# A change to a kernel

A Trainium2 kernel in raw Bass. Each change is traced through the code before it is run; then its result is given, and at the end why.

## The inputs

From the reference program:

~~~python
kernel_name = 'mk_recurrent_d1_jaxref_r2_1e5ea2'
~~~

The reference program's inputs, by name, type and shape:

~~~text
L0_attn_x: float32 [16, 1024, 512]
L0_attn_W_el: float32 [512, 24]
L0_attn_b_el: float32 [24]
L0_attn_W_le: float32 [24, 512]
L0_attn_b_le: float32 [512]
L0_ffn_router_w: float32 [8, 512]
L0_ffn_expert_weights: float32 [8, 512, 512]
~~~

## The kernel

This version passes the check below. Parts that the changes do not touch are left out, as marked.

~~~python
import math
from contextlib import ExitStack
import numpy as np
import concourse.bass as bass
from concourse import mybir
F32 = mybir.dt.float32
F16 = mybir.dt.float16
I32 = mybir.dt.int32
BF16 = mybir.dt.bfloat16
ALU = mybir.AluOpType
ACT = mybir.ActivationFunctionType
AXX = mybir.AxisListType.X
RMAX = bass.bass_isa.ReduceOp.max
P = 128
HALVES = 2
GOLAY_N, GOLAY_R = 24, 12
# ... lines 17 to 21 left out
GT = 4
U = 4
BLOCKS = (2, 4, 8, 16, 32)
def fourier_constants(E):
    H = E // 2
# ... lines 27 to 37 left out
    C = E // P
# ... lines 39 to 47 left out
    for head in (0, *range(NE - 1, 1, -1)):
        path += [(head, b) for b in range(1, NE if head == 0 else head)]
    return path
def routing_constants(NE, cap, TB):
    path = pair_path(NE)
    head, partner = np.asarray(path).T
# ... lines 54 to 62 left out
    same = np.concatenate([ramp, key, head, partner, region, carry, np.arange(P)])
    return np.concatenate([np.broadcast_to(same, (P, same.size)), lane, P * lane, own, not_before], axis=1)
def build(nc, x_in, W_el, b_el, W_le, b_le, router_w, experts, consts, out):
    B, S, E = x_in.shape
    NE = experts.shape[0]
    N = B * S
    T = N // P
    C = E // P
    H = E // 2
    CH = H // P
    Q = H // 2
    TB = U * GT
    R = T // TB
    assert R == NE and Q == P
    NL = NE + GOLAY_N
# ... lines 78 to 80 left out
    NX = NQ
    NT = NX + T
    assert NX % U == 0 and T % U == 0 and T == P
    XR = NX // U
# ... lines 85 to 90 stand in the diff
    info_dram = nc.dram_tensor("token_info", (N, INFO_W), F32, kind="Internal").ap()
    info_tiles = info_dram.rearrange("(t p) w -> p t w", p=P)
    pair_tokens = nc.dram_tensor("pair_tokens", (TROWS, P), I32, kind="Internal").ap()
    pair_slots = pair_tokens.rearrange("r (c o) -> (r c) o", o=1)
    extra_dram = nc.dram_tensor("extra_sums", (NX, P, E), F32, kind="Internal").ap()
    ctx = ExitStack()
    with ctx:
        def sb(name, shape, dt=F32):
            return ctx.enter_context(nc.sbuf_tensor(name, shape, dt))
        def sem(name):
            return ctx.enter_context(nc.semaphore(name))
        w_hi = sb("w_hi", [P, NE, C, E], F16)
        w_lo = sb("w_lo", [P, NE, C, E], F16)
        arena = sb("arena", [P, 12288])
        xbuf = sb("xbuf", [P, U, GT, E])
        xT4 = sb("xT4", [P, 2, C, GT * P])
        CW = NE + 4 * NQ + NQ * TB + P + 2 + NQ + P
        cst = sb("cst", [P, C * H + 2 * C + len(BLOCKS) + CW])
        cq_hi = sb("cq_hi", [P, 2, Q], F16)
        cq_lo = sb("cq_lo", [P, 2, Q], F16)
        c_hi = sb("c_hi", [P, CH, H], F16)
        c_lo = sb("c_lo", [P, CH, H], F16)
        wle3 = sb("wle3", [96, E], BF16)
        ident = sb("ident", [P, P])
        ident_b = sb("ident_b", [P, P], BF16)
        ident_h = sb("ident_h", [P, P], F16)
        wcat = sb("wcat", [P, C, P])
        avg = sb("avg", [P, P])
        norm2 = sb("norm2", [P, NE])
# ... lines 120 to 123 left out
        bel = sb("bel", [P, GOLAY_N])
# ... lines 125 to 141 left out
        tok = sb("tok", [P, 2, TB], I32)
# ... lines 143 to 163 left out
        psum = ctx.enter_context(nc.psum_tensor("banks", [P, 8, 512], F32))
# ... lines 165 to 172 left out
        key_c, first_c, second_c, region_c = (cst[:, o + NQ * i:o + NQ * (i + 1)] for i in range(4))
        o += 4 * NQ
        carry_c = cst[:, o:o + NQ * TB]
        o += NQ * TB
        iota_c = cst[:, o:o + P]
        o += P
        lane_c, base_c, own_c = cst[:, o:o + 1], cst[:, o + 1:o + 2], cst[:, o + 2:o + 2 + NQ]
        o += 2 + NQ
        nbefore_c = cst[:, o:o + P]
        diff = arena[:, 0:NE * CH * E].rearrange("p (s c e) -> p s c e", s=NE, c=CH)
        raw = arena[:, NE * CH * E:NE * CH * E + LH * C * E].rearrange("p (s c e) -> p s c e", s=LH, c=C)
        quart = w_lo[:, :, :, :].rearrange("p s c e -> p (s c e)").bitcast(F32).rearrange("p (s c e) -> p s c e", s=NE, c=CH)
        scr = w_hi[:, :, :, :].rearrange("p s c e -> p (s c e)").bitcast(F32)
        x01 = scr[:, 0:1024]
        junk = scr[:, 1024:2048]
        tabf = scr[:, 2048:3072].rearrange("p (c h) -> p c h", c=C)
        cf = scr[:, 3072:4096].rearrange("p (s k h) -> p s k h", s=2, k=CH)
        welraw = scr[:, 4096:4096 + C * GOLAY_N].rearrange("p (c n) -> p c n", c=C)
        welpm = scr[:, 4224:4224 + C * GOLAY_N].rearrange("p (c n) -> p c n", c=C)
        msb = scr[:, 4352:4352 + C * GOLAY_N].rearrange("p (c n) -> p c n", c=C)
        rtr = scr[0:NE, 4608:4608 + E]
        wle = scr[0:96, 5120:5120 + E]
        wlpm = scr[0:96, 5632:5632 + E]
        wlh = scr[0:96, 6144:6144 + E // 2].bitcast(BF16)
# ... lines 197 to 202 stand in the diff
        (m1, m2, mx1, mx2, zs, d2, e2, p1, p2, den, w1, w2, nlow, nhigh, fix, kmax, kmin,
         slotf) = (rsm[:, i] for i in range(18))
        oh12, ux12 = rsc[:, 2:4], rsc[:, 6:8]
        p12, w12 = (rsm[:, i:i + 2] for i in (7, 10))
        tokTf = latT[:, 0, 0:2 * P].rearrange("p (h t) -> p h t", h=2)
        to_tile = latT[:, 1, 0:2 * NT].rearrange("p (h t) -> p h t", h=2)
        onehot = xT4[:, :, :, :].rearrange("p b c n -> p (b c n)")[:, 0:T * 2 * NE].rearrange(
# ... lines 210 to 217 left out
        yp2 = raw2[:, :, H:E]
# ... lines 219 to 235 left out
            at += m
        v["st"] = v["st"].rearrange("p (r k) -> p r k", r=2)
        v["mv"] = v["mv"].rearrange("p (r k) -> p r k", r=2)
        def sems(names):
# ... lines 240 to 245 stand in the diff
        far_stored = sem("far_stored")
        c_mm, c_copied, c_lo_ready, m_mm, wel_ready, m_copied, rt_mm, wcat_raw, wmean_mm, wcat_ready, wle_ready = sems(
            "c_mm c_copied c_lo_ready m_mm wel_ready m_copied rt_mm wcat_raw wmean_mm wcat_ready wle_ready")
        norm_ready, norm_red, norm_root, wsc_ready, wpm_ready, whi_ready, wsum_ready, wlo_ready = sems(
            "norm_ready norm_red norm_root wsc_ready wpm_ready whi_ready wsum_ready wlo_ready")
        sort_init, iota_ready = sems("sort_init iota_ready")
        t1_done, t1_copied, mm1_done, latT_copied, back_done, lat_copied = sems(
            "t1_done t1_copied mm1_done latT_copied back_done lat_copied")
        stats_ready, aggr_ready, var_ready, sd_ready, newton, rstd_ready = sems(
            "stats_ready aggr_ready var_ready sd_ready newton rstd_ready")
        route_a, route_c, route_d, dx_ready, exp_ready, corr_ready, bits_copied = sems(
            "route_a route_c route_d dx_ready exp_ready corr_ready bits_copied")
# ... lines 258 to 264 stand in the diff
        ld_x2 = [sem(f"ld_x2_{i}") for i in range(U)]
        ld_e = [sem(f"ld_e{i}") for i in range(U)]
        stored = [sem(f"stored{i}") for i in range(2)]
        extra_stored = [sem(f"extra_stored{i}") for i in range(2)]
        inf_init, gidx_ready, sidx_ready, raw_ready, uv_ready, hi_ready, split_ready = sems(
            "inf_init gidx_ready sidx_ready raw_ready uv_ready hi_ready split_ready")
        coef_mul, coef_sum, coef_ready, x_done, x_scaled, acc_init, acc_ready = sems("coef_mul coef_sum coef_ready x_done x_scaled acc_init acc_ready")
        turned = [sem(f"turned{i}") for i in range(2)]
        uvT_done, hl_ready = sems("uvT_done hl_ready")
        split_seen, bits_seen, y_seen, sum_seen = sems("split_seen bits_seen y_seen sum_seen")
        bits_in, pad_ready, e_done, t_ready, z_ready, g_ready, y_done, y_copied, s_ready, sg_ready, o_ready = sems(
            "bits_in pad_ready e_done t_ready z_ready g_ready y_done y_copied s_ready sg_ready o_ready")
        yp_ready = sem("yp_ready")
        TURN = (0, 1, 3, 5)
        block = ctx.enter_context(nc.Block())
        def after(eng, s, v):
            if isinstance(v, int) and v <= 0:
                return
            eng.wait_ge(s, v)
        def rounds(eng, count, step, head=1):
            for i in range(head):
                for k in range(U):
                    step(i, k)
            with eng.Fori(head, count - 1) as i:
                for k in range(U):
# ... lines 290 to 295 stand in the diff
            with eng.Fori(XR + 1, MR - 1) as i:
                for k in range(U):
                    step(i, k)
            for k in range(U):
                step(MR - 1, k, last=True)
        def first_main(i):
            return isinstance(i, int) and i == XR
        def extra(i):
            return isinstance(i, int) and i < XR
# ... lines 305 to 308 left out
        def parts_free(eng, i, k):
            if extra(i) or (first_main(i) and k < 2):
                after(eng, uvT_done, i * U + k - 3)
            else:
                eng.wait_ge(turned[k % 2], turns_before(i, k))
        def at(i, k, ahead):
            return i + (k + ahead) // U, (k + ahead) % U
        def later_than_first(i):
# ... lines 317 to 331 stand in the diff
                sp.dma_start(xbuf[:, k], x_tiles[:, bass.ds((i * U + k) * GT, GT), :]).then_inc(ld_x[k], 16)
            def load_expert(e):
# ... lines 334 to 355 stand in the diff
                m, b = (i - XR) * U + k, k % 2
                sp.wait_ge(split_ready, i * U + k + 1)
                sp.sem_inc(split_seen, 1)
                sp.wait_ge(bits_in, m + 1)
                sp.sem_inc(bits_seen, 1)
                if first_main(i) and k < 2:
                    sp.wait_ge(x_done, NX - 4 + k + 1)
                else:
                    sp.wait_ge(y_done, m - 1)
                sp.sem_inc(y_seen, 1)
                sp.dma_start_transpose(facing[b], parts[b]).then_inc(turned[b], 16)
            def extra_sum(i, k):
                m = (i - XR) * U + k
                if not first_main(i):
                    sp.wait_ge(t_ready, m - U + 1)
                    sp.sem_inc(sum_seen, 1)
                which = sp.value_load(tile_exp[0:1, 2, bass.ds(m, 1)], min_val=0, max_val=NX - 1)
                sp.dma_start(ebuf[:, k], extra_dram[bass.ds(which, 1)].rearrange("o p e -> p (o e)")).then_inc(ld_e[k], 16)
# ... lines 374 to 377 left out
            for n in range(NX):
                if NX <= n + 3 < NX + 2:
                    turn_main(*at(n // U, n % U, 3))
                sp.wait_ge(acc_ready, n + 1)
                sp.dma_start(extra_dram[n], acc2[:, n % 2]).then_inc(extra_stored[n % 2], 16)
            sp.wait_ge(tiles_ready, 3)
            for b in range(2):
                sp.wait_ge(extra_stored[b], 16 * (NX // 2))
# ... lines 386 to 389 left out
        def _(pool):
            G = nc.gpsimd
            n = [0]
            def link(ins):
                n[0] += 1
                ins.then_inc(pch, 1)
                pool.wait_ge(pch, n[0])
            G.memset(wle, 0.0).then_inc(zeroed, 1)
            G.memset(wcat[:, :, :], 0.0).then_inc(zeroed, 1)
            G.memset(avg[:, :], 1.0 / E)
            G.memset(ones[:, :], 1.0).then_inc(ones_ready, 1)
            link(G.memset(ident[:, :], 0.0))
            G.affine_select(out=ident[:, :], in_=ident[:, :], compare_op=ALU.not_equal, fill=1.0, base=0,
                            pattern=[[-1, P]], channel_multiplier=1).then_inc(ident_ready, 1)
            pool.wait_ge(ident_ready, 1)
            G.tensor_copy(ident_b[:, :], ident[:, :])
            G.tensor_copy(ident_h[:, :], ident[:, :]).then_inc(ident_ready, 1)
            G.iota(tok[:, 1, :], pattern=[[P, TB]], base=-P * TB, channel_multiplier=1).then_inc(iota_ready, 1)
            link(G.memset(info[:, :, :], 0.0))
            G.memset(info_bits[:, :, :, GOLAY_N:GOLAY_N + 1], 1.0).then_inc(info_init, 1)
            def halves(e):
                w = raw[:, e % LH]
                pool.wait_ge(ld_w[e % LH], 16 * (e // LH + 1))
                G.tensor_tensor(diff[:, e], w[:, 0:CH], w[:, CH:C], ALU.subtract).then_inc(wdiff_ready, 1)
                pool.wait_ge(wdiff_ready, e + 1)
                pool.wait_ge(norm_ready, e + 1)
                G.tensor_tensor(w[:, 0:CH], w[:, 0:CH], w[:, CH:C], ALU.add).then_inc(wadd_ready, 1)
# ... lines 417 to 437 stand in the diff
            for h in range(2):
                pool.indirect_dma_start(out=tokT[:, h], out_offset=None, in_=pair_tokens,
                                        in_offset=bass.IndirectOffsetOnAxis(ap=trow[:, h:h + 1], axis=1)).then_inc(rows_loaded, 16)
            pool.wait_ge(info_stored, 16 * R)
            def gather(k):
                tokens = bass.IndirectOffsetOnAxis(ap=gidx[:, k:k + 1], axis=0)
                pool.indirect_dma_start(out=x2[:, k], out_offset=None, in_=x_rows, in_offset=tokens,
                                        bounds_check=N - 1, oob_is_err=False).then_inc(ld_x2[k], 16)
                pool.indirect_dma_start(out=inf2[:, k], out_offset=None, in_=info_dram, in_offset=tokens,
                                        bounds_check=N - 1, oob_is_err=False).then_inc(ld_x2[k], 16)
            def scatter_out(k):
                pool.indirect_dma_start(out=out_rows, out_offset=bass.IndirectOffsetOnAxis(ap=sidx[:, k:k + 1], axis=0),
                                        in_=o2[:, k % 2], in_offset=None,
                                        bounds_check=N - 1, oob_is_err=False).then_inc(stored[k % 2], 16)
            def extra_coef(n):
                k = n % U
                pool.wait_ge(ld_x2[k], 32 * (n // U + 1))
                after(pool, x_scaled, n - U + 1)
# ... lines 456 to 495 left out
            main_coef(XR, 1)
            main_rounds(pool, step)
            for b in range(2):
# ... lines 499 to 521 stand in the diff
                last.then_inc(c_copied, 1)
            act.wait_ge(m_mm, 1)
# ... lines 524 to 545 stand in the diff
                after(act, back_done, g - 1)
                nc.scalar.activation(latT[:, k % 2], psum[:, 2], ACT.Copy).then_inc(latT_copied, 1)
            def exps(n):
                act.wait_ge(dx_ready, n + 1)
                nc.scalar.activation(ex, dl, ACT.Exp)
                nc.scalar.activation(e2, d2, ACT.Exp).then_inc(exp_ready, 1)
            def bits_copy(n):
                act.wait_ge(corr_ready, n + 1)
                after(act, info_stored, 16 * n)
                for c in range(3):
                    last = nc.scalar.activation(info_bits[:, :, c, 0:GOLAY_N], bits.rearrange("p n t -> p t n"), ACT.Copy)
                last.then_inc(bits_copied, 1)
            def info_store(n):
# ... lines 559 to 578 stand in the diff
                if later and k == 1:
                    exps(i - 1)
                    bits_copy(i - 1)
                if k == 2:
                    act.wait_ge(var_ready, i + 1)
                    nc.scalar.activation(rt1[:, 1], rt1[:, 0], ACT.Sqrt).then_inc(sd_ready, 1)
# ... lines 585 to 596 stand in the diff
            bits_copy(R - 1)
            high(NE - 2, wscale[:, NE - 2])
            high(NE - 1, wscale[:, NE - 1])
            info_store(R - 1)
            def bits_part(i, k):
# ... lines 602 to 604 left out
                nc.scalar.activation(bits2[b], inf2[:, k, 16:64].bitcast(BF16), ACT.Copy).then_inc(bits_in, 1)
            def gather_index(i, k):
                nc.scalar.activation(gidx[:, k:k + 1], tile_tok[:, bass.ds(i * U + k, 1)], ACT.Copy).then_inc(gidx_ready, 1)
            def high_part(i, k):
# ... lines 609 to 611 left out
                nc.scalar.activation(hi4[ring(i, k)], uv2[:, b], ACT.Copy, scale=inf2[:, k, 1:2]).then_inc(hi_ready, 1)
            def turned_copy(n):
                act.wait_ge(uvT_done, n + 1)
                after(act, x_done, n - 3)
                nc.scalar.activation(hl4[n % 4], psum[:, n % 2].bitcast(F16).rearrange("p (v c n) -> p v c n", v=2, c=C),
                                     ACT.Copy).then_inc(hl_ready, 1)
            def extra_step(n):
# ... lines 619 to 630 left out
                nc.scalar.activation(t2[:, b], psum[:, 4 + k], ACT.Copy, scale=cab[:, k, 0:1]).then_inc(x_scaled, 1)
            def step(i, k, last=False):
# ... lines 633 to 638 left out
                nc.scalar.activation(ysb2[:, b, Q:E], psum[:, 2 + b, Q:E], ACT.Copy, scale=1.0 / (XS * CS)).then_inc(y_copied, 1)
# ... lines 640 to 647 left out
                nc.scalar.activation(sidx[:, k:k + 1], tile_tok[:, bass.ds(i * U + k, 1)], ACT.Copy).then_inc(sidx_ready, 1)
# ... lines 649 to 662 left out
        def _(dve):
            n = [0]
            def link(ins):
                n[0] += 1
                ins.then_inc(dch, 1)
                dve.wait_ge(dch, n[0])
# ... lines 669 to 678 left out
            dve.wait_ge(ld_x01, 16)
# ... lines 680 to 706 left out
            dve.wait_ge(ld_cst, 16)
# ... lines 708 to 727 left out
            for c in range(C):
                last = V.tensor_scalar(tabf[:, c], tab[:, c], v["q1"][:, c:c + 1], 2.0 * CS, ALU.mult, ALU.mult)
            last.then_inc(filt_ready, 1)
            dve.wait_ge(ld_small, 16 * 8)
            V.tensor_tensor(welpm[:, 0:CH], welraw[:, 0:CH], welraw[:, CH:C], ALU.add)
            V.tensor_tensor(welpm[:, CH:C], welraw[:, 0:CH], welraw[:, CH:C], ALU.subtract).then_inc(wel_ready, 1)
            V.tensor_scalar(bel[:, :], bel[:, :], -1.0, None, ALU.mult)
            V.tensor_tensor(wlr[:, 0:H], wle[:, 0:H], wle[:, H:E], ALU.add)
            link(V.tensor_tensor(wlpm[:, H:E], wle[:, 0:H], wle[:, H:E], ALU.subtract))
            V.tensor_tensor(wlpm[:, 0:Q], wlr[:, 0:Q], wlr[:, Q:H], ALU.add)
            link(V.tensor_tensor(wlpm[:, Q:H], wlr[:, 0:Q], wlr[:, Q:H], ALU.subtract))
            link(V.tensor_scalar(wlpm[:, 0:H], wlpm[:, 0:H], 0.5, None, ALU.mult))
            half = XS * CS / 2
            link(V.tensor_scalar(wlh, wlpm, half, None, ALU.mult))
            link(V.scalar_tensor_tensor(wlr, wlpm, half, wlh, ALU.mult, ALU.subtract))
# ... lines 743 to 745 left out
            V.tensor_tensor(wle3[64:96], wlr[64:96], wlm[64:96], ALU.subtract).then_inc(wle_ready, 1)
            dve.wait_ge(c_copied, 1)
            V.tensor_tensor(cqf[:, 0], cf[:, 0, 0, 0:Q], cf[:, 0, 0, Q:H], ALU.add)
            link(V.tensor_tensor(cqf[:, 1], cf[:, 0, 0, 0:Q], cf[:, 0, 0, Q:H], ALU.subtract))
# ... lines 750 to 756 stand in the diff
            dve.wait_ge(iota_ready, 1)
            link(V.tensor_copy(tokf[:, :], tok[:, 1, :]))
            dve.wait_ge(m_copied, 2)
            dve.wait_ge(zeroed, 2)
            V.tensor_tensor(wcat[:, 0:CH, NE:NL], msb[:, 0:CH], msb[:, CH:C], ALU.add)
            V.tensor_tensor(wcat[:, CH:C, NE:NL], msb[:, 0:CH], msb[:, CH:C], ALU.subtract).then_inc(wcat_raw, 1)
            dve.wait_ge(wmean_mm, 1)
            V.tensor_tensor(wcat[:, :, 0:NL], wcat[:, :, 0:NL], psum[:, 4, 0:NL].unsqueeze(1).broadcast_to([P, C, NL]),
                            ALU.subtract).then_inc(wcat_ready, 1)
# ... lines 766 to 775 left out
            def low_sums(e, scale):
                lo, hi = (t[:, bass.ds(e, 1), 0:CH].rearrange("p o c n -> p (o c) n") for t in (w_lo, w_hi))
                dve.wait_ge(whi_ready, e + 1)
                V.scalar_tensor_tensor(lo, quart[:, bass.ds(e, 1)].rearrange("p o c n -> p (o c) n"), scale[:, 1:2], hi, ALU.mult,
                                       ALU.subtract).then_inc(wsum_ready, 1)
            def low_differences(e):
                V.scalar_tensor_tensor(w_lo[:, e, CH:C], diff[:, e], wscale[:, e, 0:1], w_hi[:, e, CH:C], ALU.mult,
                                       ALU.subtract).then_inc(wlo_ready, 1)
            def stat(i, k, q):
                if q == 0:
                    dve.wait_ge(ld_x[k], 16 * (i + 1))
# ... lines 787 to 797 left out
            NONE = [None] * (U - 1) * GT
# ... lines 799 to 825 left out
            def choose(n, beside=NONE):
# ... lines 827 to 848 left out
                V.tensor_tensor(d2, m2, m1, ALU.subtract).then_inc(dx_ready, 1)
                lk(V.tensor_tensor(eq, l2, each(m2, NE), ALU.is_equal), beside[7])
                lk(V.tensor_tensor(sc, eq, along(ramp, NE), ALU.mult), beside[8])
                lk(V.tensor_reduce(mx2, over(sc), AXX, ALU.max), beside[9])
                V.tensor_tensor(oh2, sc, each(mx2, NE), ALU.is_equal)
                V.tensor_tensor(kmin, mx1, mx2, ALU.min)
                lk(V.tensor_tensor(kmax, mx1, mx2, ALU.max), beside[10])
                lk(V.scalar_tensor_tensor(kmax, kmax, float(NE), kmin, ALU.mult, ALU.add), beside[11])
                V.tensor_tensor(pairs[:, :, :], each(kmax, NQ), along(key_c, NQ), ALU.is_equal).then_inc(pairs_ready, 1)
            def weigh(n, beside=NONE):
# ... lines 859 to 861 left out
                after(dve, info_stored, 16 * n)
                V.tensor_copy(info[:, :, 0], mean4[:, :])
                V.tensor_scalar(info[:, :, 1], rstd[:, :], XS, None, ALU.mult)
                lk(V.tensor_tensor(ux12, oh12, unscale[:, :].unsqueeze(1).unsqueeze(3).broadcast_to([P, 2, NE, TB]), ALU.mult),
                   beside[0])
                lk(V.reciprocal(p1, zs), beside[1])
                lk(V.tensor_tensor(p2, e2, p1, ALU.mult), beside[2])
                lk(V.tensor_tensor(den, p1, p2, ALU.add), beside[3])
                lk(V.tensor_scalar(den, den, 1e-6, None, ALU.add), beside[4])
                lk(V.reciprocal(den, den))
                lk(V.tensor_tensor(w12, p12, each(den, 2), ALU.mult))
                V.tensor_tensor(p12, p12, w12, ALU.mult)
                lk(V.tensor_tensor(ux12, ux12, w12.unsqueeze(2).broadcast_to([P, 2, NE, TB]), ALU.mult))
# ... lines 875 to 881 stand in the diff
                dve.wait_ge(rank_mm, n + 1)
                V.tensor_scalar(tokf[:, :], tokf[:, :], float(P * TB), None, ALU.add)
                lk(V.tensor_tensor(totals[:, :, 0], totals[:, :, 0], used[:, :], ALU.add), beside[0])
                lk(V.tensor_tensor_scan(ranks.rearrange("p q t -> p (q t)"), carry_c, psum[:, 7, 0:NQ * TB], 0.0,
                                        ALU.mult, ALU.add), beside[1])
                V.tensor_copy(used[:, :], ranks[:, :, TB - 1])
# ... lines 888 to 898 stand in the diff
                following = NONE if last else tiles_of(i + 1, 0)
                if k == 1:
                    if not (isinstance(i, int) and i < 2):
                        scale_of(i - 2)
                    if not later:
                        for tile in tiles_of(i, 1) + tiles_of(i, 2) + tiles_of(i, 3):
# ... lines 905 to 911 stand in the diff
                    if later:
                        weigh(i - 1, beside=newton_steps(i))
# ... lines 914 to 926 stand in the diff
            count, end, start, tile_of, base, within, before, live, again = (tq[:, c] for c in range(9))
            dve.wait_ge(slot_ready, R)
            V.memset(tvals[:, 0, 0], 1.0)
            V.memset(tcmp[:, NQ:NQ + 1], 0.0)
            V.memset(before, 0.0)
            V.memset(again[:, 0:1], 0.0)
            link(V.tensor_tensor(count, used[:, :], region_c, ALU.subtract))
            link(V.tensor_tensor_scan(end, tvals[:, 0, 0], count, 0.0, ALU.mult, ALU.add))
            link(V.tensor_tensor(start, end, count, ALU.subtract))
            V.tensor_scalar(tcmp[:, 0:NQ], start, base_c, None, ALU.is_le)
            link(V.tensor_scalar(tile_of, start, 1.0 / P, -(P - 1) / (2.0 * P), ALU.mult, ALU.add))
            V.tensor_tensor(tone[:, :], tcmp[:, 0:NQ], tcmp[:, 1:NQ + 1], ALU.subtract)
            link(V.tensor_scalar(tile_of, tile_of, 12582912.0, None, ALU.add))
            V.tensor_tensor(tvals[:, 0, 0], region_c, start, ALU.subtract)
            link(V.tensor_scalar(tile_of, tile_of, 12582912.0, None, ALU.subtract))
# ... lines 942 to 945 left out
            V.tensor_tensor(tvals[:, 1, 2], end, base, ALU.subtract)
            link(V.tensor_tensor(within, start, base, ALU.subtract))
            V.tensor_tensor(tvals[:, 1, 0], region_c, within, ALU.subtract)
# ... lines 949 to 981 left out
            V.tensor_copy(tile_exp[:, :, :], psum[0:1, 1, 0:3 * P].rearrange("o (v t) -> o v t", v=3)).then_inc(tiles_ready, 1)
# ... lines 983 to 992 left out
            V.tensor_copy(tile_tok[:, :], psum[:, 5, 0:NT]).then_inc(tiles_ready, 1)
            def halves_of(i, k):
# ... lines 995 to 999 left out
                V.tensor_tensor(raw2[:, b, 0:H], x2[:, k, 0:H], x2[:, k, H:E], ALU.add).then_inc(raw_ready, 1)
# ... lines 1001 to 1003 left out
                V.tensor_tensor(uv2[:, b, Q:H], raw2[:, b, 0:Q], raw2[:, b, Q:H], ALU.subtract).then_inc(uv_ready, 1)
            def low_part(i, k):
# ... lines 1006 to 1008 left out
                V.scalar_tensor_tensor(lo4[ring(i, k)], uv2[:, b], inf2[:, k, 1:2], hi4[ring(i, k)], ALU.mult,
                                       ALU.subtract).then_inc(split_ready, 1)
# ... lines 1011 to 1030 left out
            def step(i, k, last=False):
# ... lines 1032 to 1041 left out
                ahead = not (last and k + 2 >= U) and not early
# ... lines 1043 to 1060 left out
                for part, sign in enumerate((ALU.add, ALU.subtract)):
                    ins = V.tensor_tensor(s2[:, b, part * H:(part + 1) * H], yp2[:, b, 0:H], ysb2[:, b, H:E], sign)
# ... lines 1063 to 1080 left out
            main_rounds(dve, step)
        @block.tensor
        def _(pe):
            mm = nc.tensor.matmul
# ... lines 1085 to 1097 stand in the diff
            for s in range(2):
                pe.wait_ge(c_copied, s + 1)
                for ih in range(CH):
                    m = 2 * s + ih
                    for kc in range(CH):
                        last = nc.tensor.matmul(psum[:, 2, m * GOLAY_N:(m + 1) * GOLAY_N], cf[:, s, kc, ih * P:(ih + 1) * P],
                                                welpm[:, 2 * s + kc], start=(kc == 0), stop=(kc == CH - 1))
            last.then_inc(m_mm, 1)
            pe.wait_ge(wcat_raw, 1)
            pe.wait_ge(ones_ready, 1)
            for c in range(C):
                last = nc.tensor.matmul(psum[:, 4, 0:NL], avg[:, :], wcat[:, c, 0:NL], start=(c == 0), stop=(c == C - 1))
# ... lines 1110 to 1123 stand in the diff
                after(pe, latT_copied, g)
                for c in range(C):
                    last = mm(psum[:, 2], wcat[:, c], xT4[:, k % 2, c], start=(c == 0), stop=(c == C - 1))
                last.then_inc(mm1_done, 1)
            def turn_back(i, k):
                pe.wait_ge(latT_copied, i * U + k + 1)
                after(pe, lat_copied, i)
                pe.sem_inc(latT_seen, 1)
                for q in range(GT):
                    t = k * GT + q
                    last = nc.tensor.transpose(psum[:, 4, t * NL:(t + 1) * NL], latT[0:NL, k % 2, q * P:(q + 1) * P],
                                               ident[0:NL, 0:NL])
                last.then_inc(back_done, 1)
            def rank(n):
                pe.wait_ge(pairs_ready, n + 1)
                onehot = pairs.rearrange("p q t -> p (q t)")
                mm(psum[:, 6, 0:NQ * TB], nbefore[:, :], onehot, start=True, stop=True)
                mm(psum[:, 7, 0:NQ * TB], ones[:, :], onehot, start=True, stop=True).then_inc(rank_mm, 1)
# ... lines 1142 to 1160 stand in the diff
            pe.wait_ge(t1_copied, T)
            for v_, col in enumerate((tsel[:, 0, 2:3], tsel[:, 0, 3:4], tslot[:, 0:1])):
                last = mm(psum[0:1, 1, v_ * P:(v_ + 1) * P], col, ident[:, :], start=True, stop=True)
            last.then_inc(exps_mm, 1)
            mm(psum[:, 3, 0:2 * P], ones[:, :], tdiag[:, :, :].rearrange("p s t -> p (s t)"), start=True,
               stop=True).then_inc(spread_mm, 1)
            pe.wait_ge(rows_float, 1)
            for h in range(2):
                last = mm(psum[:, 5, 0:NT], tokTf[:, h], to_tile[:, h], start=(h == 0), stop=(h == 1))
# ... lines 1170 to 1173 left out
            def expert(ps, r, e):
                hi, lo = hl4[r][:, 0], hl4[r][:, 1]
                for c in range(C):
                    wh = w_hi[:, bass.ds(e, 1), c].rearrange("p o n -> p (o n)")
                    wl = w_lo[:, bass.ds(e, 1), c].rearrange("p o n -> p (o n)")
# ... lines 1179 to 1190 left out
            def extra_step(n):
# ... lines 1192 to 1196 left out
                expert(psum[:, 4 + k], k, PATH[n][1]).then_inc(x_done, 1)
            def step(i, k, last=False):
# ... lines 1199 to 1206 left out
                expert(psum[:, 4 + b], b, which[0]).then_inc(e_done, 1)
# ... lines 1208 to 1211 left out
                expert(psum[:, 6 + b], b, which[1]).then_inc(e_done, 1)
# ... lines 1213 to 1231 left out
def kernel(**inputs):
# ... lines 1233 to 1241 left out
    experts = arrays["in_L0_ffn_expert_weights"].shape[0]
# ... lines 1243 to 1250 left out
~~~

## The check

Each version is built for the chip and then run in the instruction-level simulator with its race detector on. The run must end, and the outputs must be finite and agree with the reference within bounds. A version can fail by a data race, a semaphore race, a deadlock, NaN or inf, wrong values, a read of memory that it has not written, or a refusal by the build. The simulator fills memory that was never written with NaN and refuses most reads of bytes that still belong to an earlier tile.

## Change 1, to the kernel above

~~~diff
--- before.py
+++ after.py
@@ -85,6 +85,8 @@
     MR = NT // U
     TROWS = NQ * T + 2 * P
     FILLS = 3
+    NL_E = 2
+    NP_E = NE - NL_E
     x_rows = x_in.rearrange("b s e -> (b s) e")
     out_rows = out.rearrange("b s e -> (b s) e")
     x_tiles = x_rows.rearrange("(t p) e -> p t e", p=P)
@@ -197,6 +199,7 @@
         wlr = scr[0:96, 6656:6656 + E]
         wlm = scr[0:96, 7168:7168 + E // 2].bitcast(BF16)
         cqf = scr[:, 7680:7680 + H].rearrange("p (s q) -> p s q", s=2)
+        late = scr[:, 4096:4096 + NL_E * C * E].rearrange("p (s c e) -> p s c e", s=NL_E, c=C)
         xb = xbuf[:, :, :, :].rearrange("p u t e -> p (u t e)")
         lg = lat[:, 0:NE]
         eq, sc, oh1, oh2, l2, ex, dl, ux = (rsc[:, i] for i in range(8))
@@ -240,6 +243,8 @@
             return [sem(x) for x in names.split()]
         ld_x01, ld_cst, ld_small, ld_router = sems("ld_x01 ld_cst ld_small ld_router")
         ld_w = [sem(f"ld_w{i}") for i in range(LH)]
+        ld_late = [sem(f"ld_late{i}") for i in range(NL_E)]
+        norm_late, late_ready = sems("norm_late late_ready")
         ld_x = [sem(f"ld_x{i}") for i in range(U)]
         dch, pch, d_ready, act_setup, filt_ready = sems("vector_chain pool_chain d_ready act_setup filt_ready")
         ident_ready, ones_ready, info_init, zeroed = sems("ident_ready ones_ready info_init zeroed")
@@ -258,7 +263,6 @@
         pairs_ready, rank_mm, slot_ready, scattered, info_ready, info_stored = sems(
             "pairs_ready rank_mm slot_ready scattered info_ready info_stored")
         slot_seen, latT_seen, o_seen = sems("slot_seen latT_seen o_seen")
-        prep_seen = sem("prep_seen")
         wdiff_ready, wadd_ready = sems("wdiff_ready wadd_ready")
         rows_ready, rows_loaded, rows_float, exps_mm, toks_mm, diag_ready, spread_mm, tiles_ready = sems(
             "rows_ready rows_loaded rows_float exps_mm toks_mm diag_ready spread_mm tiles_ready")
@@ -290,6 +294,8 @@
                     step(i, k)
             for k in range(U):
                 step(count - 1, k, last=True)
+        def turned_early(i, k):
+            return isinstance(i, int) and i == 0 and k == 0
         def main_rounds(eng, step):
             for k in range(U):
                 step(XR, k)
@@ -317,15 +323,6 @@
             return not (isinstance(i, int) and i == 0)
         @block.sync
         def _(sp):
-            sp.dma_start(x01, x_rows[0:2, :].rearrange("n e -> (n e)").partition_broadcast(P)).then_inc(ld_x01, 16)
-            sp.dma_start(cst[:, :], consts).then_inc(ld_cst, 16)
-            sp.dma_start(welraw, W_el.rearrange("(c p) n -> p c n", p=P)).then_inc(ld_small, 16)
-            sp.dma_start(bel[:, :], b_el.partition_broadcast(P)).then_inc(ld_small, 16)
-            sp.wait_ge(zeroed, 1)
-            for g in range(3):
-                sp.dma_start(wle[32 * g:32 * g + GOLAY_N, :], W_le).then_inc(ld_small, 16)
-                sp.dma_start(wle[32 * g + GOLAY_N:32 * g + GOLAY_N + 1, :], b_le.rearrange("(a e) -> a e", a=1)).then_inc(ld_small, 16)
-            sp.dma_start(rtr, router_w).then_inc(ld_router, 16)
             def load(i, k):
                 after(sp, t1_done, GT * ((i - 1) * U + k + 1))
                 after(sp, stats_ready, (i - 1) * U + k + 1)
@@ -334,22 +331,42 @@
                 after(sp, wpm_ready, e - LH + 1)
                 after(sp, norm_ready, e - LH + 1)
                 sp.dma_start(raw[:, e % LH], experts[e].rearrange("(c p) o -> p c o", p=P)).then_inc(ld_w[e % LH], 16)
+            sp.dma_start(x01, x_rows[0:2, :].rearrange("n e -> (n e)").partition_broadcast(P)).then_inc(ld_x01, 16)
+            sp.dma_start(rtr, router_w).then_inc(ld_router, 16)
+            load(0, 0)
+            sp.dma_start(cst[:, :], consts).then_inc(ld_cst, 16)
+            sp.dma_start(welraw, W_el.rearrange("(c p) n -> p c n", p=P)).then_inc(ld_small, 16)
+            sp.dma_start(bel[:, :], b_el.partition_broadcast(P)).then_inc(ld_small, 16)
+            load(0, 1)
+            sp.wait_ge(zeroed, 1)
+            for g in range(3):
+                sp.dma_start(wle[32 * g:32 * g + GOLAY_N, :], W_le).then_inc(ld_small, 16)
+                sp.dma_start(wle[32 * g + GOLAY_N:32 * g + GOLAY_N + 1, :], b_le.rearrange("(a e) -> a e", a=1)).then_inc(ld_small, 16)
             load_expert(0)
             load_expert(1)
-            load(0, 0)
-            load(0, 1)
-            load_expert(2)
             load(0, 2)
             load(0, 3)
-            load_expert(3)
             sp.wait_ge(ld_cst, 16)
             table = pair_tokens.rearrange("(p h r) c -> p h (r c)", p=P, h=FILLS)
             for h in range(FILLS):
                 sp.dma_start(table[:, h], cst[:, 0:TROWS // FILLS].bitcast(I32)).then_inc(far_stored, 16)
-            for k in range(U):
-                load(1, k)
-                load_expert(U + k)
-            with sp.Fori(2, R) as i:
+            sp.wait_ge(wle_ready, 1)
+            sp.wait_ge(c_lo_ready, 2)
+            sp.wait_ge(wcat_ready, 1)
+            for j in range(NL_E):
+                sp.dma_start(late[:, j], experts[NP_E + j].rearrange("(c p) o -> p c o", p=P)).then_inc(ld_late[j], 16)
+            load(1, 0)
+            load_expert(2)
+            load(1, 1)
+            load(1, 2)
+            load_expert(3)
+            load(1, 3)
+            load_expert(4)
+            load(2, 0)
+            load_expert(5)
+            for k in range(1, U):
+                load(2, k)
+            with sp.Fori(3, R) as i:
                 for k in range(U):
                     load(i, k)
             def turn_main(i, k):
@@ -417,21 +434,25 @@
                 pool.wait_ge(wadd_ready, e + 1)
                 G.tensor_tensor(quart[:, e, 0], w[:, 0], w[:, 1], ALU.add)
                 G.tensor_tensor(quart[:, e, 1], w[:, 0], w[:, 1], ALU.subtract).then_inc(wpm_ready, 1)
-            def scatter(i, buf=0):
+            def scatter(i, buf):
                 pool.wait_ge(slot_ready, i + 1)
                 pool.sem_inc(slot_seen, 1)
                 for t in range(TB):
                     pool.indirect_dma_start(
                         out=pair_slots, out_offset=bass.IndirectOffsetOnAxis(ap=slot[:, buf, t:t + 1], axis=0),
                         in_=tok[:, buf, t:t + 1], in_offset=None).then_inc(scattered, 16)
-            for e in range(NE - 1):
+            pool.wait_ge(wcat_ready, 1)
+            for e in range(NP_E - 1):
                 halves(e)
-            pool.wait_ge(norm_ready, NE)
+            pool.wait_ge(norm_ready, NP_E)
+            pool.wait_ge(norm_late, NL_E)
             G.partition_all_reduce(norm_all[:, :], norm2[:, :], P, RMAX).then_inc(norm_red, 1)
-            halves(NE - 1)
+            halves(NP_E - 1)
             pool.wait_ge(far_stored, 16 * FILLS)
-            with pool.Fori(0, R - 1) as i:
-                scatter(i)
+            with pool.Fori(0, R - 2, 2) as i:
+                scatter(i, 0)
+                scatter(i + 1, 1)
+            scatter(R - 2, 0)
             scatter(R - 1, 1)
             pool.wait_ge(scattered, 16 * T)
             pool.wait_ge(rows_ready, 1)
@@ -499,23 +520,37 @@
                 pool.wait_ge(stored[b], 16 * (T // 2))
         @block.scalar
         def _(act):
+            def turn_copy(i, k, q):
+                t = (i * U + k) * GT + q
+                act.wait_ge(t1_done, t + 1)
+                if q == 0:
+                    after(act, mm1_done, i * U + k - 1)
+                nc.scalar.activation(xT4[:, k % 2, :, q * P:(q + 1) * P], psum[:, TURN[q]].rearrange("p (c n) -> p c n", c=C),
+                                     ACT.Copy).then_inc(t1_copied, 1)
             def norm(e):
                 act.wait_ge(ld_w[e % LH], 16 * (e // LH + 1))
                 nc.scalar.activation(w_lo[:, e].bitcast(BF16), raw[:, e % LH], ACT.Square,
                                      accum_out=norm2[:, e:e + 1]).then_inc(norm_ready, 1)
+            def late_norm(j):
+                act.wait_ge(ld_late[j], 16)
+                nc.scalar.activation(w_lo[:, NP_E + j].bitcast(BF16), late[:, j], ACT.Square,
+                                     accum_out=norm2[:, NP_E + j:NP_E + j + 1]).then_inc(norm_late, 1)
             act.wait_ge(d_ready, 1)
             nc.scalar.activation(v["sd"], v["ve"], ACT.Sqrt).then_inc(act_setup, 1)
+            for q in range(GT):
+                turn_copy(0, 0, q)
             act.wait_ge(d_ready, 2)
             nc.scalar.activation(v["ly"], v["cnt"], ACT.Ln).then_inc(act_setup, 1)
             act.wait_ge(d_ready, 3)
             nc.scalar.activation(v["s1"], v["arg"], ACT.Sin, scale=0.5)
             nc.scalar.activation(v["q1"], v["arg"], ACT.Sin, scale=0.25)
             nc.scalar.activation(v["q2"], v["ph"], ACT.Sin, scale=0.5).then_inc(act_setup, 1)
+            for q in range(GT):
+                turn_copy(0, 1, q)
             norm(0)
-            norm(1)
             for s in range(2):
                 act.wait_ge(c_mm, s + 1)
-                cps = psum[:, s].rearrange("p (k h) -> p k h", k=CH)
+                cps = psum[:, 6 + s].rearrange("p (k h) -> p k h", k=CH)
                 last = nc.scalar.activation(cf[:, s], cps, ACT.Copy)
                 if s == 1:
                     last = nc.scalar.activation(c_hi[:, :, :], cps, ACT.Copy)
@@ -524,22 +559,15 @@
             nc.scalar.activation(msb, psum[:, 2, 0:C * GOLAY_N].rearrange("p (c n) -> p c n", c=C), ACT.Copy,
                                  scale=1.0 / CS).then_inc(m_copied, 1)
             act.wait_ge(rt_mm, 1)
-            nc.scalar.activation(wcat[:, :, 0:NE], psum[:, 3, 0:C * NE].rearrange("p (c n) -> p c n", c=C),
+            nc.scalar.activation(wcat[:, :, 0:NE], psum[:, 4, H:H + C * NE].rearrange("p (c n) -> p c n", c=C),
                                  ACT.Copy).then_inc(m_copied, 1)
-            norm(2)
+            norm(1)
             def high(e, scale):
                 parts = w_hi[:, bass.ds(e, 1)].rearrange("p o c n -> p (o c) n")
                 nc.scalar.activation(parts[:, 0:CH], quart[:, bass.ds(e, 1)].rearrange("p o c n -> p (o c) n"), ACT.Copy,
                                      scale=scale[:, 1:2])
                 nc.scalar.activation(parts[:, CH:C], diff[:, bass.ds(e, 1)].rearrange("p o c n -> p (o c) n"), ACT.Copy,
                                      scale=scale[:, 0:1]).then_inc(whi_ready, 1)
-            def turn_copy(i, k, q):
-                t = (i * U + k) * GT + q
-                act.wait_ge(t1_done, t + 1)
-                if q == 0:
-                    after(act, mm1_done, i * U + k - 1)
-                nc.scalar.activation(xT4[:, k % 2, :, q * P:(q + 1) * P], psum[:, TURN[q]].rearrange("p (c n) -> p c n", c=C),
-                                     ACT.Copy).then_inc(t1_copied, 1)
             def latT_copy(i, k):
                 g = i * U + k
                 act.wait_ge(mm1_done, g + 1)
@@ -559,20 +587,23 @@
                 act.wait_ge(info_ready, n + 1)
                 act.wait_ge(bits_copied, n + 1)
                 act.dma_start(info_tiles[:, bass.ds(n * TB, TB), :], info[:, :, :]).then_inc(info_stored, 16)
-            NORM_AT = [(0, 1), (0, 2), (0, 3), (1, 0), (1, 2)]
+            NORM_AT = {(0, 3): 2, (1, 0): 3, (1, 1): 4, (1, 2): 5}
+            LATE_AT = {(0, 1): 0, (0, 2): 1}
             def step1(i, k, last=False):
                 ahead = not (last and k + 1 >= U)
                 later = later_than_first(i)
                 head = isinstance(i, int) and i < 2
-                if ahead:
+                if ahead and not turned_early(i, k):
                     turn_copy(*at(i, k, 1), 0)
                     turn_copy(*at(i, k, 1), 1)
                 latT_copy(i, k)
-                if ahead:
+                if ahead and not turned_early(i, k):
                     turn_copy(*at(i, k, 1), 2)
                     turn_copy(*at(i, k, 1), 3)
+                if head and (i, k) in LATE_AT:
+                    late_norm(LATE_AT[i, k])
                 if head and (i, k) in NORM_AT:
-                    norm(3 + NORM_AT.index((i, k)))
+                    norm(NORM_AT[i, k])
                 if head and (i, k) == (1, 3):
                     act.wait_ge(norm_red, 1)
                     nc.scalar.activation(norm_all[:, :], norm_all[:, :], ACT.Sqrt).then_inc(norm_root, 1)
@@ -585,12 +616,11 @@
                 if not head and k == 0:
                     info_store(i - 2)
                 if not head and k == 3:
-                    act.wait_ge(wpm_ready, NE)
+                    act.wait_ge(wpm_ready, NP_E)
+                    act.wait_ge(late_ready, NL_E)
                     act.wait_ge(wsc_ready, i)
                     high(i - 2, wsc[:, 0])
             act.wait_ge(info_init, 1)
-            for q in range(GT):
-                turn_copy(0, 0, q)
             rounds(act, R, step1, head=2)
             info_store(R - 2)
             exps(R - 1)
@@ -750,7 +780,7 @@
             link(V.tensor_scalar(cq_hi[:, :, :], cqf, 0.5, None, ALU.mult))
             V.scalar_tensor_tensor(cq_lo[:, :, :], cqf, 0.5, cq_hi[:, :, :], ALU.mult, ALU.subtract).then_inc(c_lo_ready, 1)
             dve.wait_ge(c_copied, 2)
-            V.tensor_tensor(c_lo[:, :, :], psum[:, 1].rearrange("p (k h) -> p k h", k=CH), c_hi[:, :, :],
+            V.tensor_tensor(c_lo[:, :, :], psum[:, 7].rearrange("p (k h) -> p k h", k=CH), c_hi[:, :, :],
                             ALU.subtract).then_inc(c_lo_ready, 1)
             V.tensor_copy(nbefore[:, :], nbefore_c)
             V.tensor_copy(used[:, :], region_c).then_inc(sort_init, 1)
@@ -875,7 +905,7 @@
                 V.tensor_tensor(info[:, :, 2], p1, p2, ALU.add)
                 V.tensor_tensor(info[:, :, 8:8 + NE].rearrange("p t e -> p e t"), ux12[:, 0], ux12[:, 1],
                                 ALU.add).then_inc(info_ready, 1)
-            def place(n, buf=0, beside=NONE):
+            def place(n, buf, beside=NONE):
                 lk = chain(route_d, 5 * n)
                 totals = psum[:, 7, 0:NQ * TB].rearrange("p (q t) -> p q t", q=NQ)
                 within = psum[:, 6, 0:NQ * TB].rearrange("p (q t) -> p q t", q=NQ)
@@ -888,11 +918,19 @@
                 lk(V.tensor_tensor(slots[:, :, :], within, ranks[:, :, :], ALU.add), beside[2])
                 lk(V.tensor_tensor(slots[:, :, :], slots[:, :, :], pairs[:, :, :], ALU.mult), beside[3])
                 lk(V.tensor_reduce(slotf, over(slots), AXX, ALU.add))
-                if not buf:
-                    after(dve, scattered, 16 * TB * n)
+                if not (isinstance(n, int) and n < 2):
+                    dve.wait_ge(scattered, 16 * TB * (n - 1))
                 V.tensor_copy(tok[:, buf, :], tokf[:, :])
                 V.tensor_copy(slot[:, buf, :], slotf).then_inc(slot_ready, 1)
-            def step1(i, k, last=False):
+            def late_halves(j):
+                w, e = late[:, j], NP_E + j
+                dve.wait_ge(ld_late[j], 16)
+                link(V.tensor_tensor(diff[:, e], w[:, 0:CH], w[:, CH:C], ALU.subtract))
+                dve.wait_ge(norm_late, j + 1)
+                link(V.tensor_tensor(w[:, 0:CH], w[:, 0:CH], w[:, CH:C], ALU.add))
+                V.tensor_tensor(quart[:, e, 0], w[:, 0], w[:, 1], ALU.add)
+                V.tensor_tensor(quart[:, e, 1], w[:, 0], w[:, 1], ALU.subtract).then_inc(late_ready, 1)
+            def step1(i, k, buf, last=False):
                 later = later_than_first(i)
                 if later and k == 0:
                     choose(i - 1, beside=tiles_of(i, 1) + tiles_of(i, 2) + tiles_of(i, 3))
@@ -905,7 +943,9 @@
                             tile()
                     deviations(i)
                 if later and k == 2:
-                    place(i - 1, beside=following)
+                    place(i - 1, buf, beside=following)
+                if not later and k == 2:
+                    late_halves(0)
                 if k == 3:
                     if isinstance(i, int) and i == 1:
                         scales()
@@ -914,13 +954,23 @@
                     else:
                         for step in following + newton_steps(i):
                             step()
+                        late_halves(1)
                     if not (isinstance(i, int) and i < 2):
                         low_sums(i - 2, wsc[:, 0])
             dve.wait_ge(sort_init, 1)
             dve.wait_ge(info_init, 1)
             for tile in tiles_of(0, 0):
                 tile()
-            rounds(dve, R, step1, head=2)
+            for i in range(3):
+                for k in range(U):
+                    step1(i, k, (i + 1) % 2)
+            with dve.Fori(3, R - 1, 2) as i:
+                for k in range(U):
+                    step1(i, k, 0)
+                for k in range(U):
+                    step1(i + 1, k, 1)
+            for k in range(U):
+                step1(R - 1, k, 0, last=True)
             choose(R - 1)
             place(R - 1, 1)
             weigh(R - 1)
@@ -1085,13 +1135,24 @@
             pe.wait_ge(ident_ready, 2)
             pe.wait_ge(ld_router, 16)
             for c in range(C):
-                last = nc.tensor.transpose(psum[:, 3, c * NE:(c + 1) * NE], rtr[:, c * P:(c + 1) * P], ident[0:NE, 0:NE])
+                last = nc.tensor.transpose(psum[:, 4, H + c * NE:H + (c + 1) * NE], rtr[:, c * P:(c + 1) * P], ident[0:NE, 0:NE])
             last.then_inc(rt_mm, 1)
+            def turn(i, k, q):
+                t = (i * U + k) * GT + q
+                if q == 0:
+                    pe.wait_ge(ld_x[k], 16 * (i + 1))
+                after(pe, t1_copied, t - GT + 1)
+                for c in range(C):
+                    last = nc.tensor.transpose(psum[:, TURN[q], c * P:(c + 1) * P], xbuf[:, k, q, c * P:(c + 1) * P], ident[:, :])
+                last.then_inc(t1_done, 1)
+            for k in range(2):
+                for q in range(GT):
+                    turn(0, k, q)
             pe.wait_ge(filt_ready, 1)
             for s in range(2):
                 for ih in range(CH):
                     for kc in range(CH):
-                        last = nc.tensor.matmul(psum[:, s, ih * H:(ih + 1) * H], tabf[:, 2 * s + kc, ih * P:(ih + 1) * P],
+                        last = nc.tensor.matmul(psum[:, 6 + s, ih * H:(ih + 1) * H], tabf[:, 2 * s + kc, ih * P:(ih + 1) * P],
                                                 tab[:, 2 * s + kc], start=(kc == 0), stop=(kc == CH - 1))
                 last.then_inc(c_mm, 1)
             pe.wait_ge(wel_ready, 1)
@@ -1110,14 +1171,6 @@
             last.then_inc(wmean_mm, 1)
             pe.wait_ge(c_lo_ready, 2)
             pe.wait_ge(wcat_ready, 1)
-            def turn(i, k, q):
-                t = (i * U + k) * GT + q
-                if q == 0:
-                    pe.wait_ge(ld_x[k], 16 * (i + 1))
-                after(pe, t1_copied, t - GT + 1)
-                for c in range(C):
-                    last = nc.tensor.transpose(psum[:, TURN[q], c * P:(c + 1) * P], xbuf[:, k, q, c * P:(c + 1) * P], ident[:, :])
-                last.then_inc(t1_done, 1)
             def logits(i, k):
                 g = i * U + k
                 pe.wait_ge(t1_copied, GT * (g + 1))
@@ -1142,19 +1195,17 @@
             def step1(i, k, last=False):
                 ahead = not (last and k + 1 >= U)
                 nxt = at(i, k, 1)
-                if ahead:
+                if ahead and not turned_early(i, k):
                     turn(*nxt, 0)
                     turn(*nxt, 1)
                 logits(i, k)
                 if later_than_first(i) and k == 2:
                     rank(i - 1)
-                if ahead:
+                if ahead and not turned_early(i, k):
                     turn(*nxt, 2)
                     turn(*nxt, 3)
                 turn_back(i, k)
             pe.wait_ge(sort_init, 1)
-            for q in range(GT):
-                turn(0, 0, q)
             rounds(pe, R, step1)
             rank(R - 1)
             pe.wait_ge(diag_ready, 1)
~~~

### Trace

1. The diff in order.
- Constants `NL_E = 2`, `NP_E = NE - NL_E`.
- New view `late` in `scr` (the bytes of `w_hi`).
- New semaphores `ld_late`, `norm_late`, `late_ready`; `prep_seen` deleted.
- New predicate `turned_early`.
- The sync queue is reordered, with three waits before the late loads.
- Pool: `scatter(i, buf)` alternates buffers, and `halves` covers six experts.
- ACT: early `turn_copy`, `late_norm`, c product read from banks 6 and 7, router read from bank 4, norms moved.
- DVE: bank 7 for `c_lo`, `place(n, buf)` with a new `scattered` wait, `late_halves`, a hand-written round loop of step 2.
- PE: router into bank 4, early `turn` of (0,0) and (0,1), c product in banks 6 and 7.

2. Sizes. `Q == P` gives E=512, H=256, C=4, CH=2. TB=16 and T=128 give R=NE=8. `scr` holds 8192 floats, and `late` takes 4096 + 2·4·512, ending at 8192: exactly in bounds. `diff` needs 8192 of the 12288 arena floats, leaving `raw` 4096, so LH=2. `NP_E` is 6.

3. Does `late` overwrite live scratch? It covers `welraw`, `welpm`, `msb`, `rtr`, `wle`, `wlpm`, `wlh`, `wlr`, `wlm`, `cqf`. The sync queue first does `sp.wait_ge(wle_ready, 1)`, `c_lo_ready, 2` and `wcat_ready, 1`. `wcat_ready` follows DVE's `m_copied, 2`, hence `m_mm` (last read of `welpm`) and `rt_mm` (last read of `rtr`), and follows the reads of `msb`. `cqf` is last read by the op that gives the first `c_lo_ready`; `wlr` and `wlm` by the op that gives `wle_ready`. Lines 743 to 745 are left out, but they precede that op on the same queue. The overwrite is ordered.

4. Is `late` itself overwritten early? Its bytes are `w_hi` experts 4 to 7. `high(i - 2)` runs from i=2, after `act.wait_ge(late_ready, NL_E)`; the two increments come at DVE (0,2) and (0,3), after the last reads of `late`. For `quart`, which shares `w_lo`, ACT's square write comes first and DVE does `dve.wait_ge(norm_late, j + 1)`. The in-place add is preceded by that wait and followed by a `link`. Both directions close.

5. Early turns and banks. `turn(0,0..1, q)` uses banks 0, 1, 3, 5 through `TURN`. The c product now sits in 6 and 7, the router at bank 4 columns 256 to 288. Could `wmean` write bank 4 during ACT's router read? It waits `wcat_raw`, which DVE gives only after `m_copied, 2`; no overlap. Could `rank(0)` reach bank 7 during `c_lo`? PE waits `c_lo_ready, 2` long before. Bank 2 keeps its `msb` use until `wcat_ready`. `turn(0,1,q)` waits `t1_copied` 1+q, supplied by ACT's `turn_copy(0,0,q)`; `turned_early` skips the same pair in both `step1` functions.

6. Could the sync order hang? `load(1,0)` needs t1_done 4 and stats_ready 1, both available. `load_expert(2)` needs wpm 1 and norm 1: pool's `halves(0)` after `wcat_ready`. `load_expert(3)` needs norm(1), which is in ACT setup. `load_expert(4)` needs norm(2), at ACT (0,3). `load(2,0)` needs t1_done 20 and stats 5, from PE and DVE at (0,3). `load_expert(5)` needs wpm 4, hence norm(3) at (1,0). norm(4) at (1,1) and norm(5) at (1,2) then have their loads. `norm_red` comes before ACT's wait at (1,3). `late_norm(0)` at (0,1) needs the late load, which waits only for setup work. No cycle appears.

7. Do DVE and pool agree on buffers? DVE unrolls i=0,1,2 with `(i + 1) % 2`: place(0,0) at i=1, place(1,1) at i=2. The `Fori(3, R - 1, 2)` runs i=3 and 5: place(2,0), place(3,1), place(4,0), place(5,1). Then `step1(R - 1, k, 0, last=True)` gives place(6,0), and place(7,1) follows. Pool runs `Fori(0, R - 2, 2)` over 0, 2, 4, giving pairs 0/1, 2/3, 4/5, then 6 in buffer 0 and 7 in buffer 1. The parities match. The first use of `tok[:, 1]` also follows the `tokf` copy of the iota.

8. What does the reuse wait prove? The old line was `after(dve, scattered, 16 * TB * n)`: before place(n), every scatter issued so far (batches 0 to n-1) had to be counted, so the count had only one way to be met. Now it is `dve.wait_ge(scattered, 16 * TB * (n - 1))` for n ≥ 2, meant to show that batch n-2 has let go of its buffer.

9. Which increments can meet it? Take n=2: the value is 256. Batch 0 is 16 indirect DMAs of 16 each, total 256. Batch 1 is released by `pool.wait_ge(slot_ready, i + 1)` with value 2, given by place(1), before place(2). Pool does not wait for batch 0 between `scatter(i, 0)` and `scatter(i + 1, 1)`. Both batches therefore can be in flight, all 32 DMAs incrementing the one `scattered`. Up to 512 may arrive, in any mixture, while the wait asks for 256.

10. Does one pool queue order them? The Trainium skill's DMA page says the 16 engines finish independently, and that two DMAs in flight sharing a semaphore let a later DMA's early increments fill an earlier one's count; it asks for one semaphore per in-flight slot. So 256 may be made of 240 from batch 0 plus 16 from batch 1, while a batch 0 DMA still reads `slot[:, 0, t]` or `tok[:, 0, t]`.

11. Is there another line ordering the overwrite? After the wait come `V.tensor_copy(tok[:, buf, :], tokf[:, :])` and the copy into `slot`. `slot_seen` is incremented by pool before it issues, so it says nothing of completion. The only full count is `pool.wait_ge(scattered, 16 * T)` at the end. Elsewhere the kernel keeps per-slot semaphores (`stored[k % 2]`, `extra_stored[n % 2]`, `ld_x2[k]`), but `scattered` stayed single. The suspicion stands, and repeats at n=3 with 512 (batch 2 in flight), up to n=7 with 1536.

12. Remaining places. `late_halves` operands are all SBUF on DVE. `ld_late[j]` is one semaphore per load. `norm_late` and `late_ready` are each incremented by one engine in order. No printed line uses `prep_seen`; the left-out lines cannot be checked for it.

13. Weighing. Layout, banks, buffer parity and progress hold up. The reuse wait on `scattered` is met by increments of two batches in flight, on every schedule where pool runs ahead; the detector should object to the wait itself. A tok/slot overwrite race is the same fault seen from memory and ranks second. The forecast is a semaphore race.

Verdict before the run: it fails with a semaphore race (chance of passing: 12 in 100).

### Result

The version failed with a semaphore race.

~~~text
SemaphoreRace: DVE (I-3110) waits for semaphore $167 scattered >= 256, which can be met by Pool (I-668) (incremented it to 16), Pool (I-671) (incremented it to 32), Pool (I-674) (incremented it to 48), Pool (I-677) (incremented it to 64), Pool (I-680) (incremented it to 80), Pool (I-683) (incremented it to 96), Pool (I-686) (incremented it to 112), Pool (I-689) (incremented it to 128), Pool (I-692) (incremented it to 144), Pool (I-695) (incremented it to 160), Pool (I-698) (incremented it to 176), Pool (I-701) (incremented it to 192), Pool (I-704) (incremented it to 208), Pool (I-707) (incremented it to 224), Pool (I-710) (incremented it to 240), Pool (I-713) (incremented it to 256) and also by Pool (I-720) (incremented it to 272), Pool (I-723) (incremented it to 288), Pool (I-726) (incremented it to 304), Pool (I-729) (incremented it to 320), Pool (I-732) (incremented it to 336), Pool (
~~~

## Trying a fix

Step 9 found it: I-3110 is the `n - 1` wait of place(2), asking `scattered >= 256`; Pool I-668 to I-713 are batch 0, I-720 onwards batch 1, where the message is cut. A repair needs one count per buffer, at the increments and both waits.

~~~diff
--- before.py
+++ after.py
@@ -261,6 +261,7 @@
         route_a, route_c, route_d, dx_ready, exp_ready, corr_ready, bits_copied = sems(
             "route_a route_c route_d dx_ready exp_ready corr_ready bits_copied")
-        pairs_ready, rank_mm, slot_ready, scattered, info_ready, info_stored = sems(
-            "pairs_ready rank_mm slot_ready scattered info_ready info_stored")
+        pairs_ready, rank_mm, slot_ready, info_ready, info_stored = sems(
+            "pairs_ready rank_mm slot_ready info_ready info_stored")
+        scattered = [sem(f"scattered{i}") for i in range(2)]
         slot_seen, latT_seen, o_seen = sems("slot_seen latT_seen o_seen")
         wdiff_ready, wadd_ready = sems("wdiff_ready wadd_ready")
@@ -441,5 +442,5 @@
                     pool.indirect_dma_start(
                         out=pair_slots, out_offset=bass.IndirectOffsetOnAxis(ap=slot[:, buf, t:t + 1], axis=0),
-                        in_=tok[:, buf, t:t + 1], in_offset=None).then_inc(scattered, 16)
+                        in_=tok[:, buf, t:t + 1], in_offset=None).then_inc(scattered[buf], 16)
             pool.wait_ge(wcat_ready, 1)
             for e in range(NP_E - 1):
@@ -455,5 +456,6 @@
             scatter(R - 2, 0)
             scatter(R - 1, 1)
-            pool.wait_ge(scattered, 16 * T)
+            for b in range(2):
+                pool.wait_ge(scattered[b], 16 * (T // 2))
             pool.wait_ge(rows_ready, 1)
             for h in range(2):
@@ -920,5 +922,5 @@
                 lk(V.tensor_reduce(slotf, over(slots), AXX, ALU.add))
                 if not (isinstance(n, int) and n < 2):
-                    dve.wait_ge(scattered, 16 * TB * (n - 1))
+                    dve.wait_ge(scattered[buf], 8 * TB * (n - buf))
                 V.tensor_copy(tok[:, buf, :], tokf[:, :])
                 V.tensor_copy(slot[:, buf, :], slotf).then_inc(slot_ready, 1)
~~~

The buffer equals the parity of `n`, so `8 * TB * (n - buf)` gives 256, 256, 512, 512, 768, 768 for n=2 to 7: every earlier batch of that buffer, in full. Batch n increments only after `slot_ready`, which follows the wait. Each buffer ends at 1024. One semaphore more is needed, and a left-out line naming `scattered` would break, which is unlikely. A fault hidden behind this first message is the main remaining risk. Chance of passing: 82 in 100.

The patched version passed the check.

The run confirms that the patched version passes the check; it was not run on a chip. The patch cures the fault: each buffer's wait counts all DMAs of that buffer's earlier batches, and no newer batch of it can yet be in flight. Two batches in different buffers may still overlap. It costs one more semaphore and gives up no part of the change. One count per buffer is not the only repair: by the same rule the old wait for `16 * TB * n`, put before every place(n), would also be safe, but then no two batches could overlap. The hunks were tested only together.

## Why change 1 failed

A wait for a count proves the DMAs it is meant for only if no increment ordered neither after the wait nor after the counted ones can help reach it. The message applies this rule, and the DMA page states the hazard. Before the change, `16 * TB * n` counted every scatter yet issued. By that page a chip could be harmed: increments from engines that have reached the newer batch can fill the count, and DVE may then overwrite `tok` while another engine still reads it for the older batch.

The trace in hindsight. The forecast was right. Steps 8 to 10 decided it, and the message bears them out. Step 8 leaves out the old guard `if not buf:`, by which place(7) wrote buffer 1 without this wait; the verdict does not rest on that.

Step 11's overwrite of `tok` and `slot` is the same fault seen from memory; the message does not report it, and the patched version's per-buffer wait excludes it. Step 3 leans on left-out lines 743 to 745 only by queue order, and step 12 left `prep_seen` open; that the patched version, which also lacks it, passed settles this for the check, along with the doubts over layout, banks and loading order.

To carry over. When a reuse wait no longer counts everything issued so far, as when a buffer gets a second slot, look for increments of the same semaphore that are ordered neither after the wait nor after the increments it counts; if there are any, the count no longer proves the older batch done.
